# A change to a kernel

A Trainium2 kernel in raw Bass. Each change is traced through the code before it is run; then its result is given, and at the end why.

## The inputs

The reference program's inputs, by name, type and shape:

~~~text
L0_attn_x: float32 [4, 512, 256]
L0_attn_Wx: float32 [512, 256]
L0_attn_Wz: float32 [512, 256]
L0_attn_WB: float32 [8192, 256]
L0_attn_WC: float32 [8192, 256]
L0_attn_Wdt: float32 [64, 256]
L0_attn_Wlam: float32 [64, 256]
L0_attn_Wth: float32 [4096, 256]
L0_attn_A_log: float32 [64]
L0_attn_Bn_w: float32 [128]
L0_attn_Cn_w: float32 [128]
L0_attn_B_bias: float32 [64, 128]
L0_attn_C_bias: float32 [64, 128]
L0_attn_Wout: float32 [256, 512]
L0_ffn_Wr: float32 [64, 256]
L0_ffn_Wg: float32 [64, 256, 96]
L0_ffn_Wu: float32 [64, 256, 96]
L0_ffn_Wd: float32 [64, 96, 256]
~~~

## The kernel

This version passes the check below. Parts that the changes do not touch are left out, as marked.

~~~python
from contextlib import ExitStack, nullcontext
import numpy as np
import concourse.bass as bass
from concourse import mybir
F32 = mybir.dt.float32
F32R = mybir.dt.float32r
I32, U32 = mybir.dt.int32, mybir.dt.uint32
ALU = mybir.AluOpType
ACT = mybir.ActivationFunctionType
AX_X = mybir.AxisListType.X
P = 128
BATCH, SEQ, D = 4, 512, 256
SG = 2
KD = D // P
NE, NI, TOPK = 64, 96, 8
TT = SEQ // P
RT = SG * TT
NH2 = BATCH // SG
NRB = 2 * NE
LB = NRB + NE
# ... lines 21 to 25 left out
SLOTS = LB * P
NH, HP, NS = 64, 8, 128
NP = NH // 2
# ... lines 29 to 41 left out
class Signal:
    def __init__(self, every, ctx, nc, name, ahead=0, unit=1):
        self.sem, self.first, self.unit = ctx.enter_context(nc.semaphore(name)), 1 + ahead, unit
        every.append(self)
    def at(self, n):
        return n * self.unit + self.first
# ... lines 48 to 55 left out
def build(nc, x_in, w_gu, w_down, w_router, w_att, w_x, w_z, w_dtl, w_dth, a_log, w_out, bias_in, norm_w_in,
          rank_in, ident_in, cst_in, out):
    with ExitStack() as ctx:
        signals = []
        def ev(name, ahead=0):
            return Signal(signals, ctx, nc, name, ahead)
        def arr(name):
            return Signal(signals, ctx, nc, name, unit=16)
        def soft(name):
            return Signal(signals, ctx, nc, name, ahead=-1, unit=16)
# ... lines 66 to 71 left out
        sb = sb_in(ctx)
        xs = sb("xs", [P, BATCH, KD, SEQ])
        xn = sb("xn", [P, KD, SEQ + 2])
        xh, xl = sb("xh", [P, KD, SEQ], F32R), sb("xl", [P, KD, SEQ], F32R)
        xc, sq = sb("xc", [P, KD, SEQ]), sb("sq", [P, KD, SEQ])
        std, rstd = sb("std", [P, TT]), sb("rstd", [P, TT])
        eps_ln, eps_nm, magic, half_pi = (sb(n, [P, 1]) for n in ("eps_ln", "eps_nm", "magic", "half_pi"))
        mean_w = sb("mean_w", [P, P])
        ident = sb("ident", [P, P])
        wr_sb = sb("wr_sb", [P, KD, NE])
        CST = {}
        at_col = 0
        for n, w in (("shift_mask", SEQ), ("diag_mask", CL), ("last_row", 1), ("head_mask", 4),
                     ("chunk_mask", 2), ("one_hot", 62)):
            CST[n] = (at_col, w)
            at_col += w
        cst = sb("cst", [P, at_col])
        constant = lambda n: cst[:, CST[n][0]:CST[n][0] + CST[n][1]]
        one_hot = constant("one_hot")
        before, every = sb("before", [P, P], F32R), sb("every", [P, P], F32R)
        col = sb("col", [P, 2])
        idx = sb("idx", [P, NH2 * RT * TOPK], U32)
        w8 = sb("w8", [P, NH2 * RT, TOPK])
        owner = sb("owner", [1, NRB], I32)
        need = sb("need", [1, NE // 4 + NH2], I32)
# ... lines 97 to 103 stand in the diff
            std1, rstd1 = sb("std1", [P, TT]), sb("rstd1", [P, TT])
            lmax, wsum, wrec = sb("lmax", [P, RT]), sb("wsum", [P, RT]), sb("wrec", [P, RT])
            top, slot8 = sb("top", [P, RT, TOPK]), sb("slot8", [P, RT, TOPK])
            nblk, cumb, base, past, delta, limit, part_of = (
                sb(n, [P, NE]) for n in ("nblk", "cumb", "base", "past", "delta", "limit", "part_of"))
            needf = sb("needf", [1, NE // 4])
            last_group = sb("last_group", [1, 1])
            ecol = sb("ecol", [P, 1])
            xt = [keep, sb("xt1", [P, RT, D])]
            rank_raw = xt[1][:, :, :].rearrange("p t d -> p (t d)")[:, 0:2 * P + 2]
            xg = [xh[:, :, :].bitcast(F32).rearrange("p k (b d) -> p (k b) d", d=D), xl[:, :, :].bitcast(F32).rearrange("p k (b d) -> p (k b) d", d=D),
                  sb("xg2", [P, 4, D])]
            slot, nth, fourth = (sb(n, [P, RT * TOPK]) for n in ("slot", "nth", "fourth"))
            wd = [sb(f"wd{i}", [NI, D]) for i in range(NWD)]
            xgT = [sb(f"xgT{i}", [P, KD, P]) for i in range(3)]
            sg, hh = ([sb(f"{n}{i}", [P, NI]) for i in range(2)] for n in ("sg", "hh"))
            hT = [sb(f"hT{i}", [NI, P]) for i in range(2)]
            ys = [sb(f"ys{i}", [P, 4, D]) for i in range(NYS)]
            with ExitStack() as route_ctx:
                sb = sb_in(route_ctx)
                xn1, xc1, sq1 = (sb(n, [P, KD, SEQ]) for n in ("xn1", "xc1", "sq1"))
                lg, ex, rest = (sb(n, [P, RT, NE]) for n in ("lg", "ex", "rest"))
                comb = rest
                chosen = sb("chosen", [P, RT, NE], F32R)
            rows_of = lambda a: [a[:, i, j * D:(j + 1) * D] for i in range(KD) for j in range(SEQ // D)]
            flat = lambda a: a[:, :, :].rearrange("p t n -> p (t n)")
            yk = [[a[:, k, :] for k in range(TOPK)] for a in xt] + [
                rows_of(xc) + rows_of(sq), rows_of(xc1) + rows_of(sq1)]
            acc = rows_of(xn1) + [flat(a)[:, i * D:(i + 1) * D] for a in (lg, ex) for i in range(2)]
        xd, yd = (nc.dram_tensor(n, [SLOTS, D], F32, kind="Internal").ap() for n in ("xd", "yd"))
        watt_dram = nc.dram_tensor("watt_dram", [NP, P, 2, ATW], F32R, kind="Internal").ap().bitcast(F32)
        attn_ctx = ctx
        sb = sb_in(attn_ctx)
        xbc = [sb(f"xbc{i}", [P, 4, SEQ]) for i in range(4)]
        rot = [sb(f"rot{i}", [P, 4, SEQ]) for i in range(2)]
        tmp = sb("tmp", [P, 4, SEQ])
        ths, nfr = (sb(n, [P, SEQ]) for n in ("ths", "nfr"))
        sq4 = sb("sq4", [P, 4, SEQ])
        btr = sb("btr", [P, 2, SEQ])
        x1 = sb("x1", [P, NH, TT, HP])
        rho = sb("rho", [P, NH, TT])
        x1p = [sb(f"x1p{i}", [P, P]) for i in range(4)]
        xwp = [sb(f"xwp{i}", [P, P]) for i in range(2)]
        st_in = bank[7][:, 0:ENDW]
        st = sb("st", [P, 32 * NC])
        ysb = sb("ysb", [P, TT, DIN])
        decay_t = sb("decay_t", [P, NC, NP, 2])
        dt_bc, al_bc = ([sb(f"{n}{i}", [P, SEQ]) for i in range(2)] for n in ("dt_bc", "al_bc"))
        end_bc = [sb(f"end_bc{i}", [P, ENDW]) for i in range(4)]
# ... lines 153 to 160 stand in the diff
        wdtl_sb = xbc[2][:, 0, 0:KD * 2 * NH].rearrange("p (k n) -> p k n", k=KD)
        wdth_sb = xbc[2][:, 1, 0:KD * NH].rearrange("p (k n) -> p k n", k=KD)
        neg_a = sb("neg_a", [NH, 1])
        bias = sb("bias", [P, NP, 4])
        norm_w = sb("norm_w", [P, 4])
        stdr = decay_t[0:36, :, :, :].rearrange("p k q a -> p (k q a)")
        NORM_ROWS = slice(28, 36)
        rc_in, rc = sb("rc_in", [P, 32]), sb("rc", [P, 32])
        dks = [xc[:, i, :] for i in range(2)]
        m1, own = sq[:, 0, :], sq[:, 1, :]
        cinv = sq[:, 0, 0:TT * NH].rearrange("p (t n) -> p t n", t=TT)
        one, cum = sb("one", [P, 1]), sb("cum", [P, SEQ])
        ones = one[:, :].to_broadcast([P, SEQ])
        ytmp = cum[0:CL, 0:SEQ // 2]
        afr = ths
        dth = rot[0][0:NH, 0, :]
        alpha = rot[0][0:NH, 1, :]
        alpha0 = rot[0][0:NH, 2, :]
        dect = rot[0][0:NH, 3, :]
        hrow = rot[1][0:NH, 0:3, :].rearrange("p a b -> p (a b)")[:, 0:ROWW]
        dtk = tmp[:, 0, :].rearrange("p (s t n) -> p s t n", s=2, t=TT)
        lamk = tmp[:, 1, :].rearrange("p (s t n) -> p s t n", s=2, t=TT)
        gam = tmp[:, 2, 0:TT * NH].rearrange("p (t n) -> p t n", t=TT)
        oml = tmp[:, 2, TT * NH:].rearrange("p (t n) -> p t n", t=TT)
        dlt = tmp[:, 3, 0:TT * NH].rearrange("p (t n) -> p t n", t=TT)
        coef = tmp[:, 3, TT * NH:].rearrange("p (t n) -> p t n", t=TT)
        silu_z = [sq4[:, f, :] for f in range(KI)]
        gated = rot[1]
        row_dram = nc.dram_tensor("row_dram", [NP, 2, ROWW], F32, kind="Internal").ap()
        rr_dram = [nc.dram_tensor(f"rr_dram{i}", [8, SEQ], F32, kind="Internal").ap() for i in range(2)]
        a_const, a_x = arr("a_const"), arr("a_x")
# ... lines 192 to 198 stand in the diff
        e_mean, e_xc, e_sq, e_var, e_std, e_rstd, e_xn, e_xh, e_xl = (
            ev(n) for n in "e_mean e_xc e_sq e_var e_std e_rstd e_xn e_xh e_xl".split())
        e_lg, e_sub, e_ex, e_chain, e_mask, e_rank, e_tc, e_row = (
            ev(n) for n in "e_lg e_sub e_ex e_chain e_mask e_rank e_tc e_row".split())
        e_idx, e_owner, e_w8, e_xtT, e_xt = (ev(n) for n in "e_idx e_owner e_w8 e_xtT e_xt".split())
        e_xgT, e_xe, e_gu, e_sl, e_hh, e_hTm, e_hT, e_dn, e_ys = (
            ev(n) for n in "e_xgT e_xe e_gu e_sl e_hh e_hTm e_hT e_dn e_ys".split())
        e_cm, e_aT = ev("e_cm"), ev("e_aT")
        e_xo = ev("e_xo")
        def unread(e, dst, n):
            for _ in range(n):
                e.matmul(dst.rearrange("p (t n) -> p t n", n=P), before[:, :], every[:, :].unsqueeze(1).to_broadcast([P, TT, P]), start=True, stop=True)
        def end_phase(e, n, turning=0):
            e.drain().then_inc(e_phase.sem, 1)
            unread(e, bank[2][:, :], turning)
            e.wait_ge(e_phase.sem, e_phase.at(5 * (n + 1)))
            e.nop(nofuse=True)
        def stream(s):
            if isinstance(s, int):
                return lambda k: xs[:, s, k, :]
            return lambda k: xs[:, bass.ds(s, 1), k, :].rearrange("p a t -> p (a t)")
        e_rb = ev("e_rb")
        LN_TILES = [(xc, sq, xn, xh, xl, std, rstd, bank[2], bank[3]),
                    (xc1, sq1, xn1, None, None, std1, rstd1, bank[4], bank[5])]
# ... lines 223 to 259 left out
        def layernorm_act(e, r, streams, b=None):
# ... lines 261 to 267 left out
            for r, x, xc, sq, xn, h, l, std, rstd, mb, vb in runs if b is not None else ():
                for k in range(KD):
                    e.wait_ge(e_xn.sem, e_xn.at(KD * r + k + 1))
                    e.activation(h[:, k, :], xn[:, k, 0:SEQ], ACT.Copy).then_inc(e_xh.sem, 1)
# ... lines 272 to 277 left out
        per_half = lambda a, h, n: a[:, h * n:h * n + n] if isinstance(h, int) else a[:, bass.ds(h * n, n)]
# ... lines 279 to 308 left out
        def route_act(e, g, h, r):
# ... lines 310 to 312 left out
            for p in range(4):
                e.wait_ge(e_xtT.sem, e_xtT.at(4 * g + p + 1))
                e.activation(xt[h][:, 2 * p:2 * p + 2, :].rearrange("p t d -> p (t d)"), xtb[p][:, :], ACT.Copy).then_inc(e_xt.sem, 1)
        e_mt, e_sct, e_land = ev("e_mt"), ev("e_sct"), ev("e_land")
# ... lines 317 to 319 left out
        def match_dve(e, g, h, i):
# ... lines 321 to 326 left out
            else:
                ins = e.tensor_reduce(per_half(w8, h, RT)[:, :, k], ex[:, :, :], AX_X, ALU.add)
            ins.then_inc(e_mt.sem, 1)
            e.wait_ge(e_mt.sem, e_mt.at(g * 3 * TOPK + i + 1))
        def route_dve(e, g, h, r):
# ... lines 332 to 360 left out
            step(e.tensor_tensor_scan(part_of[:, :], col[:, 1:2].to_broadcast([P, NE]), col[:, 1:2].to_broadcast([P, NE]),
                                      float(NRB - 1), ALU.mult, ALU.add))
# ... lines 363 to 371 left out
            if h == 0:
# ... lines 373 to 379 left out
                step(e.tensor_scalar(needf[:, :], part_of[0:1, 3:NE:4], full0[0:1, 0:1], float(NRB - 1), ALU.subtract, ALU.is_gt))
# ... lines 381 to 400 left out
            step(e.tensor_scalar(fourth[:, :], slot[:, :], float(NRB * P), -float((NRB + NE - HEAD) * P), ALU.is_ge, ALU.mult))
# ... lines 402 to 408 left out
            step(e.scalar_tensor_tensor(fourth[:, :], nth[:, :], 1.0 - 4.0 * P, fourth[:, :], ALU.mult, ALU.add))
            e.scalar_tensor_tensor(per_half(idx, h, RT * TOPK), slot[:, :], 4.0, fourth[:, :], ALU.mult, ALU.add).then_inc(e_idx.sem, 1)
            step(e.tensor_scalar(last_group[:, :], cumb[0:1, NE - 1:NE], -float(HEAD), 0.0, ALU.add, ALU.max))
            step(e.tensor_scalar(last_group[:, :], last_group[:, :], 0.25, 0.5 - 0.125, ALU.mult, ALU.add))
            step(e.tensor_scalar(last_group[:, :], last_group[:, :], MAGIC, None, ALU.add))
            e.tensor_scalar(need[:, NE // 4 + h:NE // 4 + h + 1], last_group[:, :], -MAGIC,
                            float(e_land.at(LB // 4 * (g // NH2) + (HEAD + NE) // 4)), ALU.add, ALU.add)
            step(e.tensor_scalar(past[:, :], cumb[:, :], col[:, 0:1], None, ALU.is_le))
            step(e.tensor_reduce(ecol[:, :], past[:, :], AX_X, ALU.add))
            if h == 0:
                e.scalar_tensor_tensor(own0[:, :], ecol[:, :], float(NE), ecol[:, :], ALU.is_lt, ALU.mult).then_inc(e_tc.sem, 1)
            else:
                e.tensor_tensor(ecol[:, :], ecol[:, :], own0[:, :], ALU.max).then_inc(e_tc.sem, 1)
            for i in range(3 * TOPK if h == 0 else 0):
                match_dve(e, g, h, i)
                if i == 2:
                    owner_dve(e, g, h)
            if h == 1:
                owner_dve(e, g, h)
            e.nop(nofuse=True).then_inc(e_w8.sem, 1)
            assert n[0] <= CHAIN
            for _ in range(CHAIN - n[0]):
                e.sem_inc(e_chain.sem, 1)
        GI = {0: 0, 2: 1, 3: 2}
# ... lines 433 to 440 stand in the diff
                e.wait_ge(e_idx.sem, e_idx.at(g + 1))
                e.wait_ge(e_xt.sem, e_xt.at(4 * (g + 1)))
# ... lines 443 to 449 stand in the diff
                done = g // NH2 * LB
                e.wait_ge(e_land.sem, e.value_load(need[0:1, NE // 4 + h:NE // 4 + h + 1], min_val=e_land.at((done + HEAD + NE) // 4),
                                                   max_val=e_land.at((done + LB) // 4)))
                e.nop(nofuse=True)
                scattered(e, 0, g // NH2)
                e.wait_ge(e_mt.sem, e_mt.at((g // NH2 + 1) * NH2 * 3 * TOPK))
            u = v * RT + t
            if u >= RING:
                e.wait_ge(e_cm.sem, e_cm.at((u - RING + 1) * TOPK))
            for k in range(TOPK):
                c = (h * RT + t) * TOPK + k
                if h == 0:
                    e.wait_ge(e_hh.sem, e_hh.at(g // NH2 * LB + min(paced(t * TOPK + k), LB - 1)))
                e.indirect_dma_start(yk[u % RING][k], None, yd[0:NRB * P, :] if h == 0 else yd, bass.IndirectOffsetOnAxis(idx[:, c:c + 1], 0)).then_inc(a_yk[u % RING * 2 + k * 2 // TOPK].sem, 16)
        def combine_dve(e, g, t, k):
            h, u = g % NH2, GI[g] * RT + t
            w = w8[:, h * RT + t, k:k + 1]
            if k % (TOPK // 2) == 0:
                s = a_yk[u % RING * 2 + k * 2 // TOPK]
                e.wait_ge(s.sem, s.at((u // RING + 1) * (TOPK // 2)))
            if k == 0:
                if u >= RT:
                    e.wait_ge(e_aT.sem, e_aT.at(u - RT + 1))
                e.tensor_scalar(acc[t], yk[u % RING][k], w, None, ALU.mult).then_inc(e_cm.sem, 1)
            else:
                e.wait_ge(e_cm.sem, e_cm.at(u * TOPK + k))
                e.scalar_tensor_tensor(acc[t], yk[u % RING][k], w, acc[t], ALU.mult, ALU.add).then_inc(e_cm.sem, 1)
        def token_pe(e, g, t):
            u = GI[g] * RT + t
            e.wait_ge(e_cm.sem, e_cm.at((u + 1) * TOPK))
            if u >= 2:
                e.wait_ge(e_xo.sem, e_xo.at(u - 1))
            for m in range(KD):
                ins = e.transpose(aTb[u % 2][:, m * P:(m + 1) * P], acc[t][:, m * P:(m + 1) * P], ident[:, :])
            ins.then_inc(e_aT.sem, 1)
        def token_dve(e, g, t):
            u, s, c = GI[g] * RT + t, (g % NH2) * SG + t // TT, slice(t % TT * P, t % TT * P + P)
            e.wait_ge(e_aT.sem, e_aT.at(u + 1))
            e.tensor_tensor(xs[:, s, :, c], xs[:, s, :, c], aTb[u % 2][:, 0:D].rearrange("p (m c) -> p m c", m=KD), ALU.add).then_inc(e_xo.sem, 1)
# ... lines 489 to 492 left out
        combined = lambda i: max(NRB + i, paced(i)) + LATE
        def blocks_pe(e, c):
# ... lines 495 to 509 left out
            def gate_up(n, v):
# ... lines 511 to 513 left out
                for k in range(KD):
                    w = wgu[:, v, k, :] if isinstance(v, int) else wgu[:, bass.ds(v, 1), k, :].rearrange("p a c -> p (a c)")
# ... lines 516 to 522 left out
            def down(n):
# ... lines 524 to 527 left out
                e.matmul(dnb[n % 2][:, 0:D], hT[n % 2][:, :], wd[(B + n) % NWD][:, :], start=True, stop=True).then_inc(e_dn.sem, 1)
# ... lines 529 to 548 left out
        def blocks_act(e, c):
            B = c * LB
            def feature_rows(n):
# ... lines 552 to 554 left out
                e.activation(xgT[n % 3][:, :, :].rearrange("p k c -> p (k c)"), xTb[n % 2][:, 0:D], ACT.Copy).then_inc(e_xe.sem, 1)
# ... lines 556 to 560 left out
            def y_out(n):
# ... lines 562 to 565 left out
                e.activation(ys[f % NYS][:, n % 4, :], dnb[n % 2][:, 0:D], ACT.Copy).then_inc(e_ys.sem, 1)
# ... lines 567 to 575 left out
        def blocks_dve(e, c):
# ... lines 577 to 587 left out
            for n in range(LB + BACK):
# ... lines 589 to 592 left out
                if 4 <= n < 4 + 3 * TOPK:
                    match_dve(e, NH2 * c + 1, 1, n - 4)
                for i in range(RT * TOPK):
                    if n == combined(i) and n < LB:
                        combine_dve(e, NH2 * c, i // TOPK, i % TOPK)
            for t in range(RT):
                for k in range(TOPK):
                    if combined(t * TOPK + k) >= LB:
# ... lines 601 to 603 left out
        def blocks_sp(e, c):
# ... lines 605 to 610 left out
            def load_x(q):
# ... lines 612 to 621 left out
                e.dma_start(xg[r % NXG][:, :, :].rearrange("p b d -> p (b d)"), by_four(xd, q)).then_inc(a_xg[r % NXG].sem, 16)
            def load_down(n, v):
                if B + n >= NWD:
                    e.wait_ge(e_dn.sem, e_dn.at(B + n - NWD + 1))
                e.dma_start(wd[(B + n) % NWD][:, :], w_down[v] if isinstance(v, int) else w_down[bass.ds(v, 1), :, :].rearrange("a i d -> (a i) d")).then_inc(a_wd[(B + n) % NWD].sem, 16)
            def store_y(q):
                r = B // 4 + q
                e.wait_ge(e_ys.sem, e_ys.at(4 * (r + 1)))
                e.dma_start(by_four(yd, q), ys[r % NYS][:, :, :].rearrange("p b d -> p (b d)")).then_inc(a_ys[r % NYS].sem, 16)
# ... lines 631 to 665 left out
        def ffn_dve(e, c, r):
# ... lines 667 to 669 left out
            for t in range(RT if c else 0):
                for k in range(TOPK):
                    combine_dve(e, NH2 * c + 1, t, k)
                token_dve(e, NH2 * c + 1, t)
        def ffn_pool(e, c):
            for t in range(RT if c == 0 else 0):
                scatter_pool(e, NH2 * c, t)
            e.sem_inc(e_sct.sem, 1)
            for t in range(RT):
                scatter_pool(e, NH2 * c + 1, t)
            scattered(e, 1, c)
            e.sem_inc(e_sct.sem, 1)
            for t in range(RT):
                gather_pool(e, NH2 * c, t)
            for t in range(RT if c else 0):
                gather_pool(e, NH2 * c + 1, t)
            if c == 0:
                for i in range(NYS):
                    e.wait_ge(a_ys[i].sem, a_ys[i].at((LB // 4 - i + NYS - 1) // NYS))
        def ffn_sp(e, c):
            for i in range(4):
                n = slice(i * NE // 4, (i + 1) * NE // 4)
                e.dma_start(wgu[:, n], w_gu[:, n]).then_inc(a_wgu.sem, 16)
            if c == 0:
                zero_fill_sp(e, 1, 1)
# ... lines 695 to 723 stand in the diff
                for m in range(KD):
                    c = (t % 2 * KD + m) * P
                    ins = e.transpose(bank[6 + t // 2][:, c:c + P], acc4[:, t, m * P:(m + 1) * P], ident[:, :])
            ins.then_inc(e_tk.sem, 1)
        def tokens_dve(e, b):
            e.wait_ge(e_tk.sem, e_tk.at(b + 1))
# ... lines 730 to 747 stand in the diff
                rows = xd[first * P:(first + NE) * P, :].rearrange("(p b) d -> p (b d)", p=P)
                for i in range(4):
                    src = xg[2][:, 0:w, :].rearrange("p a d -> p (a d)").unsqueeze(1).to_broadcast([P, n // w, w * D])
                    e.dma_start(rows[:, i * n * D:(i + 1) * n * D].rearrange("p (b d) -> p b d", d=w * D), src).then_inc(a_zf[h].sem, 16)
        a_r1, a_r2, a_roww = arr("a_r1"), arr("a_r2"), arr("a_roww")
        a_rr = [arr(f"a_rr{i}") for i in range(2)]
        a_dt, a_al, a_end = [arr(f"a_dt{i}") for i in range(2)], [arr(f"a_al{i}") for i in range(2)], [arr(f"a_end{i}") for i in range(4)]
        a_wb, a_th = [arr(f"a_wb{i}") for i in range(2)], [arr(f"a_th{i}") for i in range(2)]
        a_aw, a_tw = arr("a_aw"), arr("a_tw")
        a_wbr, a_thr = arr("a_wbr"), arr("a_thr")
        a_wst, a_tst = [arr(f"a_wst{i}") for i in range(2)], [arr(f"a_tst{i}") for i in range(2)]
        e_wbh, e_wbs, e_thh, e_ths = (ev(n) for n in "e_wbh e_wbs e_thh e_ths".split())
        is_first = lambda b: isinstance(b, int) and b == 0
        pair_of = lambda a, q: a[q] if isinstance(q, int) else a[bass.ds(q, 1)].rearrange(
            "a p w -> (a p) w" if len(a.shape) == 3 else "a p h w -> (a p) h w")
        e_th, e_tu, e_cum = ev("e_th", 1), ev("e_tu"), ev("e_cum")
        e_rnd, e_nfr, e_afr, e_cs = ev("e_rnd"), ev("e_nfr"), ev("e_afr"), ev("e_cs")
        e_xb, e_xcc = ev("e_xb"), ev("e_xcc", 2)
        e_t, e_R, e_D, e_xw, e_xp = ev("e_t", 6), ev("e_R"), ev("e_D"), ev("e_xw"), ev("e_xp")
        e_G, e_M, e_bte, e_bt = ev("e_G"), ev("e_M", 1), ev("e_bte"), ev("e_bt", 4)
        e_S, e_H, e_Y, e_yev = ev("e_S", 1), ev("e_H", 2), ev("e_Y", 3), ev("e_yev")
        e_pj, e_X, e_ssm, e_sr = ev("e_pj", 4), ev("e_X", 2), ev("e_ssm", 1), ev("e_sr")
        e_rl, e_p1, e_p2, e_p3, e_p4, e_p5, e_pc = (ev(n) for n in "e_rl e_p1 e_p2 e_p3 e_p4 e_p5 e_pc".split())
        e_z, e_sz, e_yT, e_gt, e_o = (ev(n) for n in "e_z e_sz e_yT e_gt e_o".split())
# ... lines 772 to 779 left out
        def prep_pe(e, b, r):
# ... lines 781 to 794 left out
            first = None if is_first(b) else (b - 1) * (NP // 2) + 1
            A_pe(e, b * NP, 0, first, [0, 1, 2])
            unread(e, bank[2][:, :], 16)
            A_pe(e, b * NP, 0, first, [3])
            A_pe(e, b * NP + 1, 1, first, [0, 1])
            ss_pe(e, b * NP, 0)
            A_pe(e, b * NP + 1, 1, first, [2, 3])
# ... lines 802 to 812 left out
            T_pe(e, b * NP, 0, first)
# ... lines 814 to 816 left out
        def prep_act(e, b):
# ... lines 818 to 835 left out
            e.activation(neg_a[:, :], neg_a[:, :], ACT.Copy, scale=-1.0).then_inc(e_pc.sem, 1)
# ... lines 837 to 848 left out
            e.activation(decay_t[CL:P, :, :, :], src, ACT.Copy).then_inc(e_p3.sem, 1)
# ... lines 850 to 852 left out
        e_pd, e_pu, e_p6 = ev("e_pd"), ev("e_pu"), ev("e_p6")
# ... lines 854 to 917 left out
        e_x12, e_z0 = ev("e_x12"), ev("e_z0")
# ... lines 919 to 925 left out
        def th_load_sp(e, b, q, j):
            if is_first(b):
                e.wait_ge(e_ths.sem, e_ths.at(q))
                e.nop(nofuse=True)
                e.dma_start(th_raw[:, :], pair_of(w_att, q)[:, BCW:]).then_inc(a_thr.sem, 16)
# ... lines 931 to 940 left out
        def wb_high_act(e, q, j, stored):
# ... lines 942 to 948 left out
            e.activation(wb[j % 2][:, 0, :], wb_raw[:, :], ACT.Copy).then_inc(e_wbh.sem, 1)
# ... lines 950 to 952 left out
        def th_high_act(e, q, j, stored):
# ... lines 954 to 960 left out
            e.activation(th[j % 2][:, 0, :], th_raw[:, :], ACT.Copy).then_inc(e_thh.sem, 1)
        def th_low_dve(e, q, j):
            e.wait_ge(e_thh.sem, e_thh.at(q + 1))
            e.tensor_tensor(th[j % 2][:, 1, :], th_raw[:, :], th[j % 2][:, 0, :].bitcast(F32), ALU.subtract).then_inc(e_ths.sem, 1)
# ... lines 965 to 987 left out
        def prep_sp(e, b):
            e.wait_ge(e_p4.sem, e_p4.at(b + 1))
            e.nop(nofuse=True)
            for a in range(2):
                r = slice(a * NP, (a + 1) * NP)
# ... lines 993 to 1009 left out
        def row_sp(e, dst, q, cols, sem):
            for a in range(2):
                src = row_dram[q] if isinstance(q, int) else row_dram[bass.ds(q, 1)].rearrange("a r w -> (a r) w")
                half = slice(CL * a, CL * a + CL)
                e.dma_start(dst[half, :], src[a:a + 1, cols].to_broadcast([CL, cols.stop - cols.start])).then_inc(sem, 16)
        def dt_sp(e, q, j):
            row_sp(e, dt_bc[j % 2], q, slice(0, SEQ), a_dt[j % 2].sem)
        def al_sp(e, q, j):
            row_sp(e, al_bc[j % 2], q, slice(SEQ, 2 * SEQ), a_al[j % 2].sem)
        def end_sp(e, q, j):
            row_sp(e, end_bc[j % 4], q, slice(2 * SEQ, ROWW), a_end[j % 4].sem)
# ... lines 1021 to 1066 left out
        def ss_pe(e, m, j):
            if j % 2 == 0:
                e.wait_ge(e_sr.sem, e_sr.at(m // 2 if isinstance(m, int) else m >> 1))
            e.wait_ge(e_X.sem, e_X.at(4 * (m + 1)))
            for eo in range(2):
                for ty in range(2):
                    first = 30 - 28 * (1 - ty) - 2 * (j % 2)
                    ins = e.matmul(SSB[32 * ty:32 * ty + 32, :], one_hot[:, first:first + 32], sq4[:, 2 * ty + eo, :],
                                   start=j % 2 == 0 and eo == 0, stop=j % 2 == 1 and eo == 1, skip_group_check=True)
            ins.then_inc(e_ssm.sem, 1)
        def A_act(e, m, j, parts=range(4), of=by_turns):
            if parts[0] == 0:
                e.wait_ge(e_t.sem, e_t.at(2 * (m - 3)))
            for i in parts:
                e.wait_ge(e_pj.sem, e_pj.at(4 * m + i + 1))
                e.activation(xbc[j % 4][:, i, :], of(i)[:, :], ACT.Copy, scale=norm_w[:, i:i + 1])
# ... lines 1083 to 1092 left out
        e_rc = ev("e_rc")
# ... lines 1094 to 1131 left out
        def F_dve3(e, n, j, q, types):
# ... lines 1133 to 1138 left out
            for ty in types:
                bias_of = lambda i: bias[:, bass.ds(q, 1) if not isinstance(q, int) else slice(q, q + 1), i:i + 1].rearrange("p a c -> p (a c)")
# ... lines 1141 to 1152 left out
        e_own, e_Dp = ev("e_own"), ev("e_Dp")
        def own_pool(e, n, q):
            blocks = lambda a: a.rearrange("p (c w) -> p c w", w=CL)
            r = rho[:, bass.ds(2 * q, 2) if not isinstance(q, int) else slice(2 * q, 2 * q + 2), :].rearrange("p a t -> p (a t)")
# ... lines 1157 to 1163 left out
        def XP_act(e, n, j, q):
            e.wait_ge(e_Y.sem, e_Y.at(n - 3))
            for dst, src in ((x1p, x1),):
                v = src[:, bass.ds(2 * q, 2) if not isinstance(q, int) else slice(2 * q, 2 * q + 2), :, :]
                for k in range(2):
                    o = dst[j % 4][:, :].rearrange("p (c k d) -> p c k d", c=2 * TT, k=2)[:, :, k, :]
                    in_chunk = constant("chunk_mask")[:, k:k + 1]
                    ins = e.activation(o, v.rearrange("p a t d -> p (a t) d"), ACT.Copy, scale=in_chunk)
            ins.then_inc(e_xp.sem, 1)
        G_of = [W[3][:, 0:SEQ // 2], YB[:, SEQ // 2:]]
        def G_pe(e, p, j):
# ... lines 1175 to 1179 left out
            for t in range(TT):
                for eo in range(2):
                    for a in range(2):
                        h = slice(CL * a, CL * a + CL)
# ... lines 1184 to 1195 left out
        def K_act(e, p, j, eo, x):
            e.wait_ge(e_bte.sem, e_bte.at(2 * p + eo + 1))
            e.wait_ge(e_S.sem, e_S.at(p))
            e.activation(btr[:, eo, :], XBANK[x][:, :], ACT.Copy).then_inc(e_bt.sem, 1)
        def K_dve1(e, p, j):
# ... lines 1201 to 1204 left out
            for a in range(2):
                c = slice(a * SEQ // 2, (a + 1) * SEQ // 2)
                ins = e.tensor_tensor(m1[:, c], G_of[a], dk[:, c], ALU.mult)
            ins.then_inc(e_M.sem, 1)
        def K2_pe(e, p, j):
# ... lines 1210 to 1214 left out
            for t in range(TT):
                nk = 2 if t < TT - 1 else 1
                for eo in range(2):
                    for a in range(2):
                        h = slice(CL * a, CL * a + CL)
# ... lines 1220 to 1222 left out
        def K_dve2(e, p, j, cnt):
# ... lines 1224 to 1226 left out
            for a in range(2):
                h = slice(CL * a, CL * a + CL)
# ... lines 1229 to 1246 left out
        def Y_dve(e, p, q2, n, nfr_done):
            e.wait_ge(e_Y.sem, e_Y.at(p + 1))
            if isinstance(q2, int):
                dec, cols = decay_t[CL:P, :, q2:q2 + 2, :], slice(q2 * PW, (q2 + 2) * PW)
            else:
                dec, cols = decay_t[CL:P, :, bass.ds(q2, 2), :], bass.ds(q2 * PW, 2 * PW)
# ... lines 1253 to 1260 left out
        e_ym = ev("e_ym")
        def in_turn(j, first, last):
# ... lines 1263 to 1266 left out
            K = not (first and j == 0)
            return T, A, SS, RG, K
        def turn_pe(e, b, it, first, last):
            N, Q, NB = b * NP + it * UN, it * UN, NP // UN
            for j in range(UN):
                n, q, p, jp = N + j, Q + j, N + j - 1, (j - 1) % UN
                T, A, SS, RG, K = in_turn(j, first, last)
                ac = None if is_first(b) else (b - 1) * (NP // 2) + it * 2 + (j + 3) // 2 + 1
                tc = None if is_first(b) else (b - 1) * (NP // 2) + it * 2 + (j + 2) // 2 + 1
                Y = not (first and j < 2)
# ... lines 1277 to 1280 left out
                if K:
                    G_pe(e, p, jp)
                    tr_pe(e, p, jp, 0, 0)
                if last and j == 2:
                    unread(e, SSB[:, :], 8)
                if last and j >= 2:
                    z_pe(e, b, j - 2)
                if K:
                    tr_pe(e, p, jp, 1, 0 if last and j >= 2 else 1)
                if A:
                    A_pe(e, n + 3, j + 3, ac, [0, 1], behind_transposes)
                if last and j == 1:
                    e.wait_ge(e_sr.sem, e_sr.at((b + 1) * (NP // 2)))
                    e.nop(nofuse=True)
                if last and j >= 1:
                    unread(e, SSB[:, :], 18 if j == 1 else 2)
                if K:
                    K2_pe(e, p, jp)
                if A:
                    A_pe(e, n + 3, j + 3, ac, [2, 3], behind_transposes)
                if not (last and j >= 2):
                    T_pe(e, n + 2, j + 2, tc)
        def turn_act(e, b, it, first, last):
            N, Q, NB = b * NP + it * UN, it * UN, NP // UN
            for j in range(UN):
# ... lines 1306 to 1313 stand in the diff
                    T_act2(e, n + 1, j + 1)
                if RG:
                    R_act(e, gm + 1)
                if K:
                    K_act(e, p, jp, 0, 0)
                if last and j >= 2:
                    z_act(e, b, j - 2)
                if K:
                    K_act(e, p, jp, 1, 0 if last and j >= 2 else 1)
                if A:
                    A_act(e, n + 3, j + 3, [0], behind_transposes)
                if T:
                    XP_act(e, n + 1, j + 1, q + 1)
                if A:
                    A_act(e, n + 3, j + 3, [1], behind_transposes)
                if RG:
                    e.activation(std[:, 0:1], half_pi[:, 0:1], ACT.Sin)
                if is_first(b) and not last:
                    wb_high_act(e, q + 4, j, it * 2 + j // 2 + 2)
                if is_first(b) and not (last and j >= 1):
                    th_high_act(e, q + 3, j + 1, it * 2 + (j + 1) // 2 + 1)
                if A:
                    A_act(e, n + 3, j + 3, [2, 3], behind_transposes)
        def turn_pool(e, b, it, first, last):
            N, Q, NB = b * NP + it * UN, it * UN, NP // UN
            for j in range(UN):
                n, q, p, jp = N + j, Q + j, N + j - 1, (j - 1) % UN
# ... lines 1341 to 1350 stand in the diff
                    own_pool(e, n + 1, q + 1)
                F_pool(e, n, j, [0])
                F_pool(e, n, j, [1])
        def turn_dve(e, b, it, first, last):
            N, Q, NB = b * NP + it * UN, it * UN, NP // UN
            for j in range(UN):
                n, q, p, jp = N + j, Q + j, N + j - 1, (j - 1) % UN
                T, A, SS, RG, K = in_turn(j, first, last)
                gm = b * (NP // 2) + it * 2 + j // 2
                if T:
                    T_dve1(e, n + 1, j + 1, b * (NP // 2) + it * 2 + (j + 1) // 2 + 1)
                F_dve2(e, n, j, b * (NP // 2) + it * 2 + j // 2 + 1)
                if T:
                    T_dve2(e, n + 1, j + 1)
                if K:
                    K_dve1(e, p, jp)
                if j % 2 == 1 and not (first and j == 1):
                    Y_dve(e, n - 2, q - 3, b * (NP // 2) + it * 2 + (j - 3) // 2, n + 1 + T)
                F_dve1(e, n, j, b * NB + it + 1)
                if RG:
# ... lines 1371 to 1378 stand in the diff
                    th_low_dve(e, q + 3, j + 1)
                if K:
                    K_dve2(e, p, jp, b * NB + it + (j > 0))
        def turn_sp(e, b, it, first, last):
            N, Q, NB = b * NP + it * UN, it * UN, NP // UN
            for j in range(UN):
                n, q, p, jp = N + j, Q + j, N + j - 1, (j - 1) % UN
                T, A, SS, RG, K = in_turn(j, first, last)
                gm = b * (NP // 2) + it * 2 + j // 2
                if is_first(b) and not (last and j >= 1):
                    wb_store_sp(e, q + 3, j + 1)
                if is_first(b) and not last:
                    wb_load_sp(e, b, q + 4, j)
                if is_first(b) and not (last and j >= 2):
                    th_store_sp(e, q + 2, j)
                if not (last and j >= 2):
                    e.wait_ge(e_tu.sem, e_tu.at(n + 1))
                    e.nop(nofuse=True)
                    dt_sp(e, q + 2, j + 2)
                    e.wait_ge(e_H.sem, e_H.at(n - 1))
                    e.nop(nofuse=True)
                    end_sp(e, q + 2, j + 2)
                if not (last and j >= 1):
                    e.wait_ge(e_th.sem, e_th.at(n + 2))
                    e.nop(nofuse=True)
# ... lines 1404 to 1433 left out
            unread(e, SSB[:, :], 2)
            K2_pe(e, p, j)
            z_pe(e, b, 3)
            Y_pe(e, p, j, 0)
        def pairs_act(e, b):
            N, NB, G = b * NP, NP // UN, b * (NP // 2)
            T_act2(e, N, 0)
            A_act(e, N + 2, 2, [0, 1])
            T_act3(e, N, 0)
            if is_first(b):
                th_high_act(e, 2, 0, 1)
                wb_high_act(e, 3, 1, 1)
            A_act(e, N + 2, 2, [2, 3])
            e.wait_ge(e_x12.sem, e_x12.at(b + 1))
            XP_act(e, N, 0, 0)
            turn_act(e, b, 0, True, False)
            with e.Fori(1, NB - 1) as it:
                turn_act(e, b, it, False, False)
            turn_act(e, b, NB - 1, False, True)
            p, j = N + NP - 1, UN - 1
            K_act(e, p, j, 0, 0)
            z_act(e, b, 2)
            K_act(e, p, j, 1, 0)
            z_act(e, b, 3)
# ... lines 1458 to 1464 stand in the diff
            turn_pool(e, b, 0, True, False)
            with e.Fori(1, NB - 1) as it:
                turn_pool(e, b, it, False, False)
            turn_pool(e, b, NB - 1, False, True)
        def pairs_dve(e, b):
            N, NB, G = b * NP, NP // UN, b * (NP // 2)
            T_dve1(e, N, 0, G + 1)
            T_dve2(e, N, 0)
            if is_first(b):
                th_low_dve(e, 2, 0)
            if is_first(b):
                wb_low_dve(e, 3, 1)
            turn_dve(e, b, 0, True, False)
            with e.Fori(1, NB - 1) as it:
                turn_dve(e, b, it, False, False)
            turn_dve(e, b, NB - 1, False, True)
            p, j = N + NP - 1, UN - 1
            K_dve1(e, p, j)
            K_dve2(e, p, j, (b + 1) * NB)
            Y_dve(e, p, NP - 2, (b + 1) * (NP // 2) - 1, N + NP)
        def pairs_sp(e, b):
            N, NB, G = b * NP, NP // UN, b * (NP // 2)
            e.wait_ge(e_th.sem, e_th.at(N + 1))
            e.nop(nofuse=True)
# ... lines 1489 to 1514 left out
        def tail_pe(e, b):
# ... lines 1516 to 1522 left out
            if gathers(b):
# ... lines 1524 to 1530 left out
        def tail_dve(e, b, s):
# ... lines 1532 to 1536 left out
            if gathers(b):
# ... lines 1538 to 1546 left out
        def start_signals(e, n):
            for v in signals[n::5]:
                if v.first:
                    e.sem_inc(v.sem, v.first)
# ... lines 1551 to 1574 left out
        def _(e):
            start_signals(e, 1)
            e.wait_ge(a_const.sem, a_const.at(NCONST))
            e.activation(before[:, :], rank_raw[:, 0:P], ACT.Copy)
            e.activation(every[:, :], rank_raw[:, P:2 * P], ACT.Copy)
            e.activation(col[:, :], rank_raw[:, 2 * P:], ACT.Copy).then_inc(e_init.sem, 1)
# ... lines 1581 to 1595 left out
        def _(e):
            start_signals(e, 2)
            e.memset(mean_w[:, :], 1.0 / D)
# ... lines 1599 to 1665 left out
def arrays_of(a):
# ... lines 1667 to 1670 left out
    def tiles(w, eo):
        w = w.reshape(NP, 2, -1, eo, D).transpose(0, 3, 4, 1, 2).reshape(NP, eo, KD, P, P)
# ... lines 1673 to 1707 left out
def kernel(**inputs):
# ... lines 1709 to 1716 left out
    got = r.results[0]["out_x"]
    return np.ascontiguousarray(got.transpose(0, 3, 2, 1).reshape(BATCH, SEQ, D))
~~~

## The check

Each version is built for the chip and then run in the instruction-level simulator with its race detector on. The run must end, and the outputs must be finite and agree with the reference within bounds. A version can fail by a data race, a semaphore race, a deadlock, NaN or inf, wrong values, a read of memory that it has not written, or a refusal by the build. The simulator fills memory that was never written with NaN and refuses most reads of bytes that still belong to an earlier tile.

## Change 1, to the kernel above

~~~diff
--- before.py
+++ after.py
@@ -97,7 +97,7 @@
         rest0 = sb("rest0", [P, NE])
         full0, own0 = sb("full0", [P, 1]), sb("own0", [P, 1])
         keep = sb("keep", [P, RT, D])
-        ic = [sb(f"ic{i}", [P, 1], U32) for i in range(2)]
+        ic = [sb(f"ic{i}", [P, 1], U32) for i in range(4)]
         with ExitStack() as ffn_ctx:
             sb = sb_in(ffn_ctx)
             wgu = sb("wgu", [P, NE, KD, NI2])
@@ -153,8 +153,8 @@
         rr_bc = [sb(f"rr_bc{i}", [P, 4, SEQ]) for i in range(2)]
         wb, th = ([sb(f"{n}{i}", [P, 2, w], F32R) for i in range(2)] for n, w in (("wb", BCW), ("th", THW)))
         wb_raw, th_raw = keep[:, 0:4, :].rearrange("p t d -> p (t d)"), sb("th_raw", [P, D])
-        acc4, ykq = keep[:, 4:8, :], sb("ykq", [P, D])
-        stage = [ykq, th_raw]
+        acc4 = keep[:, 4:8, :]
+        got = [sb(f"got{i}", [P, D]) for i in range(4)]
         wx_sb = xbc[3][:, 0:KD, :]
         wz_sb = xbc[0][:, 0:KD, :]
         wo_sb = xbc[0][:, KD:, :].rearrange("p a b -> p (a b)").rearrange("p (f m) -> p f m", f=KI)
@@ -192,7 +192,7 @@
         a_wgu, a_out = arr("a_wgu"), arr("a_out")
         a_yz = arr("a_yz")
         a_zf, a_sc = [arr(f"a_zf{i}") for i in range(NH2)], soft("a_sc")
-        a_sp = [soft(f"a_sp{i}") for i in range(2)]
+        a_sp = [soft(f"a_sp{i}") for i in range(4)]
         a_xg, a_wd, a_ys = ([arr(f"{n}{i}") for i in range(c)] for n, c in (("a_xg", NXG), ("a_wd", NWD), ("a_ys", NYS)))
         a_yk = [soft(f"a_yk{i}") for i in range(2 * RING)]
         e_init, e_phase = ev("e_init"), ev("e_phase")
@@ -433,8 +433,8 @@
         def scattered(e, h, c):
             if h == 1:
                 e.wait_ge(a_sc.sem, a_sc.at(RT * TOPK * (c + 1)))
-            for i in range(2 if h == 0 else 0):
-                e.wait_ge(a_sp[i].sem, a_sp[i].at(RT * TOPK // 2 * (c + 1)))
+            for i in range(4 if h == 0 else 0):
+                e.wait_ge(a_sp[i].sem, a_sp[i].at(RT * TOPK // 4 * (c + 1)))
         def scatter_pool(e, g, t):
             h = g % NH2
             if t == 0:
@@ -443,7 +443,7 @@
                 e.wait_ge(a_zf[h].sem, a_zf[h].at(8 - 4 * h))
             for k in range(TOPK):
                 c = (h * RT + t) * TOPK + k
-                e.indirect_dma_start(xd[0:NRB * P, :] if h == 0 else xd, bass.IndirectOffsetOnAxis(idx[:, c:c + 1], 0), xt[h][:, t, :], None).then_inc((a_sp[k % 2] if h == 0 else a_sc).sem, 16)
+                e.indirect_dma_start(xd[0:NRB * P, :] if h == 0 else xd, bass.IndirectOffsetOnAxis(idx[:, c:c + 1], 0), xt[h][:, t, :], None).then_inc((a_sp[k % 4] if h == 0 else a_sc).sem, 16)
         def gather_pool(e, g, t):
             h, v = g % NH2, GI[g]
             if t == 0:
@@ -695,29 +695,37 @@
                 rows = yd[(HEAD + NE) * P:NRB * P, :].rearrange("(p b) d -> p (b d)", p=P)
                 e.dma_start(rows.rearrange("p (b d) -> p b d", d=D), xg[2][:, 0:1, :].to_broadcast([P, NRB - HEAD - NE, D])).then_inc(a_yz.sem, 16)
             blocks_sp(e, c)
-        e_gc, e_ic, e_az, e_tk, e_xst = (ev(n) for n in "e_gc e_ic e_az e_tk e_xst".split())
-        a_gk = soft("a_gk")
+        e_gc, e_gw, e_ic, e_tk, e_xst = (ev(n) for n in "e_gc e_gw e_ic e_tk e_xst".split())
+        a_gk = [soft(f"a_gk{i}") for i in range(4)]
         gathers = lambda b: isinstance(b, int)
-        def index_pool(e, n, q, j, first):
-            c = bass.ds(first + q, 1) if not isinstance(first + q, int) else slice(first + q, first + q + 1)
-            e.tensor_copy(ic[j % 2][:, :], idx[:, c]).then_inc(e_ic.sem, 1)
-            e.wait_ge(e_ic.sem, e_ic.at(n + 1))
-            e.nop(nofuse=True)
-        def gather_turn_pool(e, b, n, q, j):
-            e.wait_ge(e_gc.sem, e_gc.at(n))
-            e.nop(nofuse=True)
-            index_pool(e, n, q, j, RT * TOPK + b * NP)
-            e.indirect_dma_start(ykq[:, :], None, yd, bass.IndirectOffsetOnAxis(ic[j % 2][:, 0:1], 0)).then_inc(a_gk.sem, 16)
-        def gather_turn_dve(e, b, n, q, it, j):
-            tile = bass.ds(it >> 1, 1) if not isinstance(it, int) else slice(it >> 1, (it >> 1) + 1)
-            w = w8[:, :, :].rearrange("p t k -> p (t k)")
-            c = RT * TOPK + b * NP + q
-            w = w[:, c:c + 1] if isinstance(c, int) else w[:, bass.ds(c, 1)]
-            acc = acc4[:, tile, :].rearrange("p a d -> p (a d)")
-            e.wait_ge(e_az.sem, e_az.at(b + 1))
-            e.wait_ge(a_gk.sem, a_gk.at(n + 1))
-            e.nop(nofuse=True)
-            e.scalar_tensor_tensor(acc, ykq[:, :], w, acc, ALU.mult, ALU.add).then_inc(e_gc.sem, 1)
+        def gather_prep_pool(e, b):
+            n, c, w = NP * b, RT * TOPK + NP * b, w8[:, :, :].rearrange("p t k -> p (t k)")
+            def row(i):
+                if n + i >= 4:
+                    e.wait_ge(e_gc.sem, e_gc.at(n + i - 3))
+                    e.nop(nofuse=True)
+                e.indirect_dma_start(got[i % 4][:, :], None, yd, bass.IndirectOffsetOnAxis(idx[:, c + i:c + i + 1], 0)).then_inc(a_gk[i % 4].sem, 16)
+            def add(i):
+                acc = acc4[:, i // TOPK, :]
+                e.wait_ge(a_gk[i % 4].sem, a_gk[i % 4].at((n + i) // 4 + 1))
+                e.nop(nofuse=True)
+                if i % TOPK == 0:
+                    e.tensor_scalar(acc, got[i % 4][:, :], w[:, c + i:c + i + 1], None, ALU.mult).then_inc(e_gc.sem, 1)
+                else:
+                    e.tensor_scalar(got[i % 4][:, :], got[i % 4][:, :], w[:, c + i:c + i + 1], None, ALU.mult).then_inc(e_gw.sem, 1)
+                    e.wait_ge(e_gw.sem, e_gw.at(n - n // TOPK + i - i // TOPK))
+                    e.wait_ge(e_gc.sem, e_gc.at(n + i))
+                    e.nop(nofuse=True)
+                    e.tensor_tensor(acc, acc, got[i % 4][:, :], ALU.add).then_inc(e_gc.sem, 1)
+            if b == 1:
+                e.wait_ge(e_tk.sem, e_tk.at(1))
+                e.nop(nofuse=True)
+            for i in range(3):
+                row(i)
+            for i in range(NP):
+                if i + 3 < NP:
+                    row(i + 3)
+                add(i)
         def tokens_pe(e, b):
             e.wait_ge(e_gc.sem, e_gc.at((b + 1) * NP))
             for t in range(TT):
@@ -730,18 +738,19 @@
             for i in range(2):
                 x = xs[:, SG + b, :, i * 2 * P:(i + 1) * 2 * P].rearrange("p m (t c) -> p m t c", t=2)
                 e.tensor_tensor(x, x, bank[6 + i][:, :].rearrange("p (t m c) -> p m t c", t=2, m=KD), ALU.add)
-        def stage_act(e, b, n, q, it, j):
-            tile = (b - SG) * TT + (it >> 1)
-            e.wait_ge(a_sp[j % 2].sem, a_sp[j % 2].at(RT * TOPK // 2 + (b - SG) * (NP // 2) + it * 2 + j // 2))
-            e.nop(nofuse=True)
-            e.activation(stage[j % 2][:, :], keep[:, bass.ds(tile, 1), :].rearrange("p a d -> p (a d)"), ACT.Copy).then_inc(e_xst.sem, 1)
-        def scatter_turn_pool(e, b, n, q, it, j):
-            e.wait_ge(a_sp[j % 2].sem, a_sp[j % 2].at(RT * TOPK // 2 + (b - SG) * (NP // 2) + it * 2 + j // 2))
-            e.nop(nofuse=True)
-            index_pool(e, n, q, j, (b - SG) * NP)
-            e.wait_ge(e_xst.sem, e_xst.at(n - SG * NP + 1))
-            e.nop(nofuse=True)
-            e.indirect_dma_start(xd[0:NRB * P, :], bass.IndirectOffsetOnAxis(ic[j % 2][:, 0:1], 0), stage[j % 2][:, :], None).then_inc(a_sp[j % 2].sem, 16)
+        def scatter_prep_pool(e, b):
+            n = (b - SG) * NP
+            for i in range(NP):
+                j = i % 4
+                e.wait_ge(a_sp[j].sem, a_sp[j].at(RT * TOPK // 4 + (b - SG) * (NP // 4) + i // 4))
+                e.nop(nofuse=True)
+                e.tensor_copy(ic[j][:, :], idx[:, bass.ds(n + i, 1)]).then_inc(e_ic.sem, 1)
+                e.tensor_copy(got[j][:, :], keep[:, bass.ds((b - SG) * TT + i // TOPK, 1), :].rearrange("p a d -> p (a d)")).then_inc(e_xst.sem, 1)
+                e.wait_ge(e_ic.sem, e_ic.at(n + i + 1))
+                e.nop(nofuse=True)
+                e.wait_ge(e_xst.sem, e_xst.at(n + i + 1))
+                e.nop(nofuse=True)
+                e.indirect_dma_start(xd[0:NRB * P, :], bass.IndirectOffsetOnAxis(ic[j][:, 0:1], 0), got[j][:, :], None).then_inc(a_sp[j].sem, 16)
         def zero_fill_sp(e, h, w):
             n = NE // 4
             for first in ((0, NE) if h == 0 else (NRB,)):
@@ -1306,8 +1315,6 @@
                 n, q, p, jp = N + j, Q + j, N + j - 1, (j - 1) % UN
                 T, A, SS, RG, K = in_turn(j, first, last)
                 gm = b * (NP // 2) + it * 2 + j // 2
-                if not gathers(b):
-                    stage_act(e, b, n, q, it, j)
                 if not (first and j == 0):
                     T_act3(e, n, j)
                 if T:
@@ -1341,10 +1348,6 @@
                 T, A, SS, RG, K = in_turn(j, first, last)
                 gm = b * (NP // 2) + it * 2 + j // 2
                 D_pool(e, n, j)
-                if gathers(b):
-                    gather_turn_pool(e, b, n, q, j)
-                else:
-                    scatter_turn_pool(e, b, n, q, it, j)
                 if T:
                     e.wait_ge(e_xcc.sem, e_xcc.at(n + 1))
                     e.nop(nofuse=True)
@@ -1371,8 +1374,6 @@
                     R_dve(e, gm + 1)
                 F_dve3(e, n, j, q, [0])
                 F_dve3(e, n, j, q, [1])
-                if gathers(b):
-                    gather_turn_dve(e, b, n, q, it, j)
                 if is_first(b) and not last:
                     wb_low_dve(e, q + 4, j)
                 if is_first(b) and not (last and j >= 1):
@@ -1458,7 +1459,9 @@
         def pairs_pool(e, b):
             N, NB, G = b * NP, NP // UN, b * (NP // 2)
             if gathers(b):
-                e.memset(acc4, 0.0).then_inc(e_az.sem, 1)
+                gather_prep_pool(e, b)
+            else:
+                scatter_prep_pool(e, b)
             e.wait_ge(e_x12.sem, e_x12.at(b + 1))
             e.nop(nofuse=True)
             own_pool(e, N, 0)
~~~

### Trace

1. The hunks in order.
 - `ic` grows from 2 to 4 tiles of 4 bytes.
 - `ykq` and `stage` go, and `got[0..3]` `[P, D]` arrive.
 - `a_sp` goes from 2 to 4 semaphores, with `scattered` and `scatter_pool` recounted by 4.
 - `e_az` goes, `e_gw` is new, and `a_gk` becomes 4 semaphores.
 - The per-turn gather (Pool and DVE) becomes `gather_prep_pool`.
 - The per-turn scatter (ACT and Pool) becomes `scatter_prep_pool`.
 - The calls leave `turn_act`, `turn_pool` and `turn_dve`. `pairs_pool` now runs the whole gather or scatter before its `e_x12` wait.

2. Constants: TT = 4, RT = 8, TOPK = 8, NP = 32, SG = 2. `soft` gives first = 0, so at(n) = 16n. `ev` gives at(n) = n + 1, and the start increment supplies the 1.

3. Does the `a_sp` split still count right? In ffn c = 0, `scatter_pool` issues 64 DMAs, 16 per semaphore through `k % 4`. `scattered(0, 0)` waits for `RT * TOPK // 4 * 1` = 16. In `scatter_prep_pool` at b = 2, i = 0 waits for 16 + 0, i = 4 for 17 on `a_sp[0]`, and i = 31 for 16 + 7 on `a_sp[3]`. At b = 3, i = 0 waits for 24, and b = 2 left exactly 24. The end is 32, which is what `scattered(0, 1)` asks. In the attention part each wait names the full count issued so far on its semaphore. The Trainium skill's DMA page warns that two DMAs sharing a semaphore can fill a partial count; no partial count is waited for here.

4. Can `ic[j]` or `got[j]` be overwritten while a scatter still reads it? The reuse at i + 4 waits on `a_sp[j]` for the DMA of i, so its reads have ended. Both copies increment (`e_ic`, `e_xst`) and the DMA waits on both at n + i + 1. At b = 2, i = 0 that is at(1); at b = 3, i = 31 it is at(64). The old `index_pool` also counted gathers in `e_ic`, but that caller is gone, so starting at n = 0 is consistent.

5. Source of the scatter: column n + i of `idx`, tile `(b - SG) * TT + i // TOPK` of `keep`. For b = 3, i = 31: column 63, tile 7, equal to t * TOPK + k for t = 7, k = 7. Values match.

6. Gather, b = 0. Rows 0, 1, 2 are issued, then in the loop row(3) and add(0). row(3) has n + i = 3 and needs no wait, since `got[3]` is fresh. row(4) waits for e_gc.at(1), which add(0) posts, and that is the last reader of `got[0]`. A middle trip, i = 12: row(15) waits for at(12), posted by add(11), the user of `got[3]`. The last row, 31, is issued at i = 28 and waits for at(28), posted by add(27). No row waits for an add that comes after it, so Pool does not block itself.

7. Completion of the gather: add(i) waits `a_gk[i % 4].at((n + i) // 4 + 1)`. For i = 0 that is 1, for i = 31 it is 8. At b = 1, i = 0 it is 9, and b = 0 left 8. The next DMA on the same semaphore is issued only after this add, so another transfer cannot fill the count.

8. `e_gw`: i = 1 waits at(1), i = 7 at(7), i = 9 at(9 - 1 = 8), i = 31 at(28). At b = 1, i = 1: 32 - 4 + 1 = 29, after 28 increments. Exact. The following `tensor_tensor` also waits for `e_gc.at(n + i)`, so the read-modify-write of `acc` sees the previous one. The GPSIMD page requires a completion wait only where another core's partitions are read; these stay per partition and wait anyway.

9. The memset is gone. Who writes `acc` first? At i = 0, 8, 16, 24, `tensor_scalar` writes the whole tile `i // TOPK`, which covers tiles 0 to 3 of `acc4`. The seven adds follow. The sum order is unchanged; only the multiply-add is split into two instructions.

10. Is `acc4` still read by `tokens_pe(0)` when b = 1 starts? `e_tk.at(1)` is posted by its last transpose, and the wait precedes every row and add. Could that wait hang? `tokens_pe(0)` needs `e_gc.at(32)`, met at Pool's entry to batch 0. Its place in the printed `tail_pe` is behind `gathers(b)`, with details left out; nothing printed makes it need Pool's batch 1. Rows of b = 1 wait e_gc.at(29), at(30), at(31), all already posted.

11. Ordering before `e_x12`: the gathers used to come after that wait and now precede it. They read `yd` and `idx`, and the scatters read `keep` and `idx` and write `xd`. Part of the printed ordering is `end_phase`, a barrier over five engines; the calls that place it are left out. The old memset of `acc4`, part of `keep`, already stood before `e_x12`. That supports a barrier before each batch but does not show it. The old ACT `stage_act` read `keep` on the engine that wrote it, whereas Pool now reads it across engines; this is the widest opening, resting on the same barrier. `wb_raw` uses tiles 0 to 3 of `keep` and `acc4` uses tiles 4 to 7, so batch 0's weight loads do not meet the gathers.

12. Who else used the removed tiles? `stage[1]` was `th_raw`; no new line touches it, so that sharing shrinks. Removing ACT's and DVE's per-turn waits removes only gather and scatter dependencies. `tokens_pe` still waits 32 and 64 on `e_gc`, which Pool posts 32 times a batch.

13. Operands: Pool gets `tensor_scalar` with a `[P, 1]` SBUF scalar, `tensor_tensor` and `tensor_copy`, all in SBUF fp32 or U32. No PSUM is touched. The indirect DMAs stay on Pool. `idx[:, c + i]` is static for integer b, and the dynamic b still goes through `ic`.

14. Space: the tiles' own bytes grow by 3 KiB plus 8 bytes. The printed base tiles add to 52,156 bytes. The attention tiles, with D = 256, DIN = 512, NC = 8, BCW = 1024 and THW = 256 inferred from shapes, add to 150,296 without `end_bc`. That is 202,452 + 16 * ENDW, and ENDW is at most 512 since it fits one bank. The worst is 210,644 against about 212,800, so it fits on what is printed. The ffn side grows only by the two small `ic` tiles; NWD and NYS are left out. Five more semaphores bring the printed set to roughly 160; the core has 256, of which some are reserved.

15. Weighing: all counts are exact and every buffer reuse has its wait. The riskiest new access is Pool's early read of `keep` and `idx` in `scatter_prep_pool`, closed by the `e_phase` wait in `end_phase` if it stands between routing and the batch. The second is `acc4` reused at b = 1, closed by `e.wait_ge(e_tk.sem, e_tk.at(1))`. The forecast is a pass, with a race as the remaining risk.

Verdict before the run: it passes the check (chance of passing: 74 in 100).

### Result

The version passed the check. It also gave the right result on a Trainium2 chip.

## Why change 1 passed

A near version failed with a semaphore race:

~~~text
SemaphoreRace: Pool (I-23434) waits for semaphore $108 a_sp0 >= 528, which can be met by Pool (I-23375) (incremented it to 528) and also by Pool (I-23411) (incremented it to 544): on hardware the wait may pass after either.
~~~

From that version to this one:

~~~diff
--- before.py
+++ after.py
@@ -193,5 +193,5 @@
         a_yz = arr("a_yz")
         a_zf, a_sc = [arr(f"a_zf{i}") for i in range(NH2)], soft("a_sc")
-        a_sp = [soft(f"a_sp{i}") for i in range(2)]
+        a_sp = [soft(f"a_sp{i}") for i in range(4)]
         a_xg, a_wd, a_ys = ([arr(f"{n}{i}") for i in range(c)] for n, c in (("a_xg", NXG), ("a_wd", NWD), ("a_ys", NYS)))
         a_yk = [soft(f"a_yk{i}") for i in range(2 * RING)]
@@ -434,6 +434,6 @@
             if h == 1:
                 e.wait_ge(a_sc.sem, a_sc.at(RT * TOPK * (c + 1)))
-            for i in range(2 if h == 0 else 0):
-                e.wait_ge(a_sp[i].sem, a_sp[i].at(RT * TOPK // 2 * (c + 1)))
+            for i in range(4 if h == 0 else 0):
+                e.wait_ge(a_sp[i].sem, a_sp[i].at(RT * TOPK // 4 * (c + 1)))
         def scatter_pool(e, g, t):
             h = g % NH2
@@ -444,5 +444,5 @@
             for k in range(TOPK):
                 c = (h * RT + t) * TOPK + k
-                e.indirect_dma_start(xd[0:NRB * P, :] if h == 0 else xd, bass.IndirectOffsetOnAxis(idx[:, c:c + 1], 0), xt[h][:, t, :], None).then_inc((a_sp[k % 2] if h == 0 else a_sc).sem, 16)
+                e.indirect_dma_start(xd[0:NRB * P, :] if h == 0 else xd, bass.IndirectOffsetOnAxis(idx[:, c:c + 1], 0), xt[h][:, t, :], None).then_inc((a_sp[k % 4] if h == 0 else a_sc).sem, 16)
         def gather_pool(e, g, t):
             h, v = g % NH2, GI[g]
@@ -743,5 +743,5 @@
             for i in range(NP):
                 j = i % 4
-                e.wait_ge(a_sp[i % 2].sem, a_sp[i % 2].at(RT * TOPK // 2 + (b - SG) * (NP // 2) + max(i // 2 - 1, 0)))
+                e.wait_ge(a_sp[j].sem, a_sp[j].at(RT * TOPK // 4 + (b - SG) * (NP // 4) + i // 4))
                 e.nop(nofuse=True)
                 e.tensor_copy(ic[j][:, :], idx[:, bass.ds(n + i, 1)]).then_inc(e_ic.sem, 1)
@@ -751,5 +751,5 @@
                 e.wait_ge(e_xst.sem, e_xst.at(n + i + 1))
                 e.nop(nofuse=True)
-                e.indirect_dma_start(xd[0:NRB * P, :], bass.IndirectOffsetOnAxis(ic[j][:, 0:1], 0), got[j][:, :], None).then_inc(a_sp[i % 2].sem, 16)
+                e.indirect_dma_start(xd[0:NRB * P, :], bass.IndirectOffsetOnAxis(ic[j][:, 0:1], 0), got[j][:, :], None).then_inc(a_sp[j].sem, 16)
         def zero_fill_sp(e, h, w):
             n = NE // 4
~~~

The easiest place to break is the refill of `got[j]` and `ic[j]` while earlier scatters are still in flight. Four buffers let up to four DMAs be outstanding, so each reuse must know that its own DMA has ended. `a_sp[j].at(RT * TOPK // 4 + (b - SG) * (NP // 4) + i // 4)` names every increment issued so far on that semaphore. At b = 2, i = 4 it asks for 17 · 16 = 272, after 256 from the ffn and 16 from i = 0. No other DMA on `a_sp[0]` is in flight.

The near version kept four buffers on two semaphores. At i = 4 it waited `a_sp[0]` for 32 + max(4 // 2 - 1, 0) = 33, which is 528. Scatters 0 and 2 had both been issued on it, raising it to 528 and then 544. The message gives these values; that I-23375, I-23411 and I-23434 are i = 0, i = 2 and the wait of i = 4 is likely.

The deciding rule is in the message and in the Trainium skill's DMA page: two unordered DMAs in flight on one semaphore can fill each other's count, so each in-flight slot that is waited for alone needs its own. Hence the recount to `RT * TOPK // 4` in `scattered` and `a_sp[k % 4]` in `scatter_pool`. The passing version ran right on the chip; the near version on a chip is not run.

The trace in hindsight. Steps 3 and 4 decided it: full counts per semaphore and the reuse wait for each buffer, with the shared-semaphore hazard named. A false statement: step 10 says `e_gc.at(32)` is "met at Pool's entry to batch 0". On entry no gather add has run; the 32nd increment comes from add(31), the last one, though still before the `e_x12` wait, so its conclusion stands. Steps 10, 11 and 14 rested partly on left-out lines: the place of `tokens_pe`, the barrier ahead of the early reads of `keep`, `idx` and `yd`, and `ENDW`. The pass settles that the build found space and that the checker found no race or deadlock there.

To carry over. When a ring of DMA buffers is deepened, recount its completion semaphores too: with fewer semaphores than slots, a wait for the older DMA can be met by a newer one that is ordered neither after the wait nor after the older DMA, so give each slot its own and wait for the full count issued on it.
